# Windowed attention with parallel top-two routed experts over normalized tokens

A Trainium2 kernel in raw Bass, and a series of changes to it. Each change is traced through the code, then its result is given.

The kernel normalizes the tokens, computes router logits, and sorts each token's two copies into `routed` by expert with indirect stores. The main loop then runs `NE` times `UE` turns, and each turn handles one 128-token attention tile and one 256-row expert unit. TensorE does transposes and matmuls into `S`, `M`, `FM` and `HB`. ScalarE and VectorE evacuate these banks and split values into high and low `F32R` parts, while GpSimd normalizes q and k and stages `xs`; a last loop gathers the expert rows and adds them with their weights. The five engine programs are ordered only by counting semaphores, and `scratch` serves several phases under different views.

## The inputs

The reference program's inputs, by name, type and shape:

~~~text
L0_attn_x: float32 [8, 1024, 256]
L0_attn_wq: float32 [256, 256]
L0_attn_bq: float32 [256]
L0_attn_wk: float32 [256, 256]
L0_attn_bk: float32 [256]
L0_attn_wv: float32 [256, 256]
L0_attn_bv: float32 [256]
L0_attn_wo: float32 [256, 256]
L0_attn_bo: float32 [256]
L0_attn_qn_w: float32 [16]
L0_attn_kn_w: float32 [16]
L0_ffn_Wr: float32 [8, 256]
L0_ffn_W1: float32 [8, 256, 1024]
L0_ffn_W2: float32 [8, 1024, 256]
~~~

## The kernel

This version passes the check below.

~~~python
import concourse.bass as bass
from concourse import mybir
from contextlib import ExitStack
P = 128
def attention_and_experts(nc, x, wq, bq, wk, bk, wv, bv, wo, bo, qn_w, kn_w, Wr, W1, W2, out):
    F32, F32R, BF16, I32 = mybir.dt.float32, mybir.dt.float32r, mybir.dt.bfloat16, mybir.dt.int32
    ALU = mybir.AluOpType
    ACT = mybir.ActivationFunctionType
    AX = mybir.AxisListType
    B, T, D = x.shape
    NE, _, FF = W1.shape
    TOPK = 2
    H, WIN = 16, 64
    DH = D // H
    N = B * T
    NT = N // P
    TB = T // P
    DC = D // P
    FCH = FF // P
    ROWS = N * TOPK
    UNIT = ROWS // NT
    US = UNIT // P
    UE = (ROWS // NE) // UNIT
    assert TB == UE and B == NE and WIN * 2 == P
    HP = 4
    NP = H // 2
    NU = HP * 2 * DC
    G4 = 4
    NG = NT // G4
    LN_EPS, RMS_EPS = 1e-5, 1.1920928955078125e-07
    NEG = -1.0e30
    xt = x.rearrange("b t d -> (b t) d").rearrange("(n p) d -> p n d", p=P)
    ot = out.rearrange("b t d -> (b t) d").rearrange("(n p) d -> p n d", p=P)
    routed = nc.dram_tensor("routed_rows", [ROWS + UNIT, D], F32).ap()
    expert_out = nc.dram_tensor("expert_rows", [ROWS, D], F32).ap()
    routed_t = routed.rearrange("(n p) d -> p n d", p=P)
    expert_t = expert_out.rearrange("(n p) d -> p n d", p=P)
    W1v = W1.rearrange("e (c p) f -> p e c f", p=P)
    W2v = W2.rearrange("e (f p) d -> p e f d", p=P)
    ctx = ExitStack()
    with ctx:
        def sb(name, shape, dt=F32):
            return ctx.enter_context(nc.sbuf_tensor(name, shape, dt))
        def sem(name):
            return ctx.enter_context(nc.semaphore(name))
        xn_all = sb("xn_all", [P, NT + 2, D])
        scratch = sb("scratch", [P, 2 * NU, P])
        e_sb, pT_sb = scratch[:, 0:NU, :], scratch[:, NU:, :]
        raw = sb("raw", [P, 2, 1024])
        w1h, w1l = sb("w1h", [P, DC, FF], F32R), sb("w1l", [P, DC, FF], F32R)
        w2h, w2l = sb("w2h", [P, FCH, D], F32R), sb("w2l", [P, FCH, D], F32R)
        wqkvh, wqkvl = sb("wqkvh", [P, DC, 3 * D], F32R), sb("wqkvl", [P, DC, 3 * D], F32R)
        woh, wol = sb("woh", [P, DC, D], F32R), sb("wol", [P, DC, D], F32R)
        masks = sb("masks", [P, 2, 2, P], BF16)
        ident = sb("ident", [P, P])
        identb = sb("identb", [P, P], BF16)
        upper = sb("upper", [P, P], BF16)
        onesb = sb("onesb", [P, P], BF16)
        wrT = sb("wrT", [P, DC, NE])
        qkv_bias = sb("qkv_bias", [P, 3 * D])
        bo_b = sb("bo_b", [P, D])
        nw = sb("nw", [P, 2, DH])
        qw = sb("qw", [P, DH])
        minus_half = sb("minus_half", [P, 1])
        xs = sb("xs", [P, D])
        xTh, xTl = sb("xTh", [P, DC, P], F32R), sb("xTl", [P, DC, P], F32R)
        qkb = sb("qkb", [P, 2 * D])
        sq = sb("sq", [P, 2 * D])[:, :]
        ss = sb("ss", [P, 2 * H])
        rms = sb("rms", [P, 2 * H])
        qT = sb("qT", [P, NP, 2, 2, WIN], F32R)
        kT = sb("kT", [P, NP, WIN + P], F32R)
        v0, v1 = sb("v0", [P, D]), sb("v1", [P, D])
        at = sb("at", [P, D])
        aTh, aTl = sb("aTh", [P, DC, P], F32R), sb("aTl", [P, DC, P], F32R)
        nmax = sb("nmax", [P, NU])
        lsum = sb("lsum", [P, NU])
        rl = sb("rl", [P, NU])
        xres = sb("xres", [P, D])
        xg = sb("xg", [P, US, D])
        gTh, gTl = sb("gTh", [P, DC, UNIT], F32R), sb("gTl", [P, DC, UNIT], F32R)
        hf = sb("hf", [P, 2, 2 * UNIT])
        hh, hl = sb("hh", [P, FCH, UNIT], F32R), sb("hl", [P, FCH, UNIT], F32R)
        ysb = sb("ysb", [P, US, D])
        wr_sb = xres[0:NE, :]
        logits = xg[:, :, :].rearrange("p n (t e) -> p (n t) e", e=NE)
        stats = sb("stats", [P, G4, 6])
        mv = sb("mv", [P, G4, 2])
        rstd = sb("rstd", [P, G4])
        wtop = sb("wtop", [P, TOPK, NT + 2 * G4])
        pidx = sb("pidx", [P, TOPK, NT + 2 * G4], I32)
        ist = sb("ist", [P, 2, TOPK, G4], I32)
        wst = sb("wst", [P, 2, TOPK, G4])
        flat = scratch[:, :, :].rearrange("p u k -> p (u k)")
        xin = flat[:, 0:2 * G4 * D].rearrange("p (s n d) -> p s n d", s=2, d=D)
        xs4 = flat[:, 2048:2048 + G4 * D].rearrange("p (n d) -> p n d", d=D)
        xT4 = flat[:, 3072:3072 + G4 * D].rearrange("p (n c t) -> p n c t", c=DC, t=P)
        def arr(k):
            return flat[:, k * 512:(k + 1) * 512]
        qk4 = e_sb[:, :, :].rearrange("p u k -> p (u k)").rearrange("p (s h x y d) -> p s h x y d", s=2, h=H, x=2, y=2)
        xst = flat[:, 2048:2048 + 2 * G4 * D].rearrange("p (s n d) -> p s n d", s=2, d=D)
        gath = flat[:, 0:2 * G4 * TOPK * D].rearrange("p (s n k d) -> p s n k d", s=2, k=TOPK, d=D)
        ost = raw[:, :, :].rearrange("p s (n d) -> p s n d", d=D)
        S = ctx.enter_context(nc.psum_tensor("scores_ps", [P, HP, 512], F32))
        M = ctx.enter_context(nc.psum_tensor("attn_ps", [P, 512], F32))
        FM = ctx.enter_context(nc.psum_tensor("ffn_ps", [P, 512], F32))
        HB = ctx.enter_context(nc.psum_tensor("hidden_ps", [P, 2, 512], F32))
        names = """pool_held dve_held const_loaded weights_loaded const_made attn_hi attn_split raw_loaded0 raw_loaded1
            w_hi w_split pool_step dve_step xin_loaded0 xin_loaded1 stats_ready rstd_ready
            xs4_ready xn_kept x4_ps x4T_ready logit_ps logit_ready wr_ps sel_ready prefix_ps
            gap_ready gap_exp staged scattered0 scattered1 pad_ready pad_written
            xs_ready xT_ps xT_ready qk_ps qk_biased sq_ready ss_ready qw_ready qkn_ready v_ps v_ready
            qk4_hi qk4_ready qkT_ps khalo_ready qkT_even qkT_odd s_ps max_ready exp_done pT_ps pT_low
            pT_high pv_ps at_ready aT_ps aTh_ready aT_ready o_ps acc_done xres_loaded xres_ready
            xg_loaded gT_ps gTh_ready gT_ready h_ps h_evicted h_split y_ps y_evicted y_stored
            idx_staged gathered0 gathered1 combined stored0 stored1""".split()
        s = {n: sem(n) for n in names}
        raw_loaded = [s["raw_loaded0"], s["raw_loaded1"]]
        xin_loaded = [s["xin_loaded0"], s["xin_loaded1"]]
        scattered = [s["scattered0"], s["scattered1"]]
        gathered = [s["gathered0"], s["gathered1"]]
        stored = [s["stored0"], s["stored1"]]
        PIECES = 4
        N_CONST = 4 + 2 + 1
        GROUP_DMAS = G4 * TOPK
        def f32(ap):
            return ap.bitcast(F32)
        def w_piece(e, k):
            if k < 2:
                return W1v[:, bass.ds(e, 1), k, :]
            return W2v[:, bass.ds(e, 1), 4 * (k - 2):4 * (k - 1), :]
        def w_part(h1, h2, k):
            if k < 2:
                return h1[:, k, :]
            return h2[:, 4 * (k - 2):4 * (k - 1), :].rearrange("p f d -> p (f d)")
        def start(engine, name, by=1):
            engine.sem_inc(s[name], by)
        block = ctx.enter_context(nc.Block())
        @block.sync
        def _(sp):
            def load(dst, src):
                sp.dma_start(dst, src).then_inc(s["const_loaded"], 16)
            start(sp, "y_stored", 16)
            for r in range(2):
                start(sp, f"stored{r}", 16)
            for k, w in enumerate((wq, wk, wv, wo)):
                sp.dma_start(raw[:, :, k * D:(k + 1) * D],
                             w.rearrange("(c p) n -> p c n", p=P)).then_inc(s["weights_loaded"], 16)
            for k, b in enumerate((bq, bk, bv)):
                load(qkv_bias[:, k * D:(k + 1) * D], b.rearrange("(o n) -> o n", o=1).to_broadcast([P, D]))
            load(bo_b[:, :], bo.rearrange("(o n) -> o n", o=1).to_broadcast([P, D]))
            for k, w in enumerate((qn_w, kn_w)):
                load(nw[:, k, :], w.rearrange("(o n) -> o n", o=1).to_broadcast([P, DH]))
            load(wr_sb, Wr)
            with sp.Fori(0, NG // 2) as g2:
                for r in range(2):
                    sp.wait_ge(s["xs4_ready"], g2 * 2 + r + 1)
                    sp.dma_start(xin[:, r], xt[:, bass.ds(g2 * 2 * G4 + r * G4, G4), :]
                                 ).then_inc(xin_loaded[r], 16)
            sp.wait_ge(s["pad_ready"], 1)
            sp.dma_start(routed_t[:, NT * US:(NT + 1) * US, :], ysb[:, :, :]).then_inc(s["pad_written"], 16)
            def load_piece(e, k):
                sp.dma_start(raw[:, k % 2, :], w_piece(e, k)).then_inc(raw_loaded[k % 2], 16)
            sp.wait_ge(s["attn_split"], 2)
            load_piece(0, 0)
            load_piece(0, 1)
            for k in range(PIECES):
                sp.wait_ge(s["w_split"], k + 1)
                load_piece(k // 2, (k + 2) % PIECES)
            for r in range(2):
                sp.wait_ge(scattered[r], 16 * GROUP_DMAS * (NG // 2))
            sp.wait_ge(s["pad_written"], 16)
            sp.dma_start(xg[:, :, :], routed_t[:, 0:US, :]).then_inc(s["xg_loaded"], 16)
            with sp.Fori(0, NE) as e:
                def turn(i, last):
                    sp.wait_ge(s["gT_ps"], i + 1)
                    sp.dma_start(xg[:, :, :], routed_t[:, bass.ds((i + 1) * US, US), :]
                                 ).then_inc(s["xg_loaded"], 16)
                    sp.wait_ge(s["acc_done"], i + 1)
                    sp.dma_start(xres[:, :], xt[:, bass.ds(i, 1), :]).then_inc(s["xres_loaded"], 16)
                    if last:
                        for k in range(2):
                            sp.wait_ge(s["w_split"], (e + 1) * PIECES + k + 1)
                            load_piece((e + 1) % NE, k + 2)
                    sp.wait_ge(s["y_evicted"], i + 2)
                    sp.dma_start(expert_t[:, bass.ds(i * US, US), :], ysb[:, :, :]).then_inc(s["y_stored"], 16)
                    if last:
                        for k in range(2):
                            sp.wait_ge(s["w_split"], (e + 1) * PIECES + k + 3)
                            load_piece((e + 2) % NE, k)
                with sp.Fori(0, UE - 1) as j:
                    turn(e * UE + j, False)
                turn(e * UE + (UE - 1), True)
            with sp.Fori(0, NG // 2) as g2:
                for r in range(2):
                    sp.wait_ge(s["combined"], g2 * 2 + r + 1)
                    sp.dma_start(ot[:, bass.ds(g2 * 2 * G4 + r * G4, G4), :], ost[:, r]).then_inc(stored[r], 16)
            for r in range(2):
                sp.wait_ge(stored[r], 16 * (NG // 2 + 1))
                sp.wait_ge(raw_loaded[r], 16 * (2 * NE + 3))
            sp.wait_ge(s["xg_loaded"], 16 * (NT + 1))
        @block.gpsimd
        def _(pool):
            steps = [0]
            def step(ins, base=0):
                steps[0] += 1
                ins.then_inc(s["pool_step"], 1)
                pool.wait_ge(s["pool_step"], base + steps[0])
            def wait(name, value):
                pool.wait_ge(s[name], value)
                pool.sem_inc(s["pool_held"], 1)
            start(pool, "xn_kept")
            nc.gpsimd.memset(minus_half[:, :], -0.5)
            nc.gpsimd.memset(onesb[:, :], 1.0)
            nc.gpsimd.memset(upper[:, :], 1.0)
            nc.gpsimd.memset(masks[:, :, :, :], 0.0)
            step(nc.gpsimd.memset(ident[:, :], 0.0))
            step(nc.gpsimd.affine_select(out=ident[:, :], in_=ident[:, :], pattern=[[-1, P]], base=0,
                                         compare_op=ALU.not_equal, fill=1.0, channel_multiplier=1))
            nc.gpsimd.tensor_copy(identb[:, :], ident[:, :])
            nc.gpsimd.affine_select(out=upper[:, :], in_=upper[:, :], pattern=[[1, P]], base=0,
                                    compare_op=ALU.is_gt, fill=0.0, channel_multiplier=-1)
            for h in range(2):
                m = masks[h * WIN:(h + 1) * WIN, :, :, :].rearrange("p j a c -> p (j a) c")
                step(nc.gpsimd.affine_select(out=m, in_=m, pattern=[[0, 4], [1, P]], base=0,
                                             compare_op=ALU.is_gt, fill=NEG, channel_multiplier=-1))
                step(nc.gpsimd.affine_select(out=m, in_=m, pattern=[[0, 4], [-1, P]], base=WIN,
                                             compare_op=ALU.is_ge, fill=NEG, channel_multiplier=1))
                m0 = masks[h * WIN:(h + 1) * WIN, 0, 0, :]
                step(nc.gpsimd.affine_select(out=m0, in_=m0, pattern=[[1, P]], base=-WIN,
                                             compare_op=ALU.is_ge, fill=NEG, channel_multiplier=0))
            nc.gpsimd.memset(xn_all[:, NT:, :], 0.0).then_inc(s["const_made"], 1)
            base0 = steps[0]
            with pool.Fori(0, NG) as g:
                wait("stats_ready", g + 1)
                steps[0] = 0
                step(nc.gpsimd.tensor_scalar(rstd[:, :], mv[:, :, 1], LN_EPS, None, ALU.add), base0 + g)
                nc.gpsimd.tensor_tensor(rstd[:, :], rstd[:, :], minus_half[:, :].to_broadcast([P, G4]),
                                        ALU.pow).then_inc(s["rstd_ready"], 1)
                wait("xs4_ready", g + 3)
                nc.gpsimd.tensor_copy(xn_all[:, bass.ds(g * G4, G4), :], xs4).then_inc(s["xn_kept"], 1)
            base0 += NG
            def stage(t):
                if not (isinstance(t, int) and t == 0):
                    wait("xT_ps", t)
                nc.gpsimd.tensor_copy(xs[:, :], xn_all[:, bass.ds(t, 1), :]).then_inc(s["xs_ready"], 1)
            def rms_norm(t, base):
                pool.wait_ge(s["qk_biased"], t + 1)
                nc.gpsimd.tensor_tensor(sq, qkb[:, :], qkb[:, :], ALU.mult).then_inc(s["sq_ready"], 1)
                wait("ss_ready", t + 1)
                step(nc.gpsimd.tensor_scalar(rms[:, :], ss[:, :], 1.0 / DH, RMS_EPS, ALU.mult, ALU.add), base)
                step(nc.gpsimd.tensor_tensor(rms[:, :], rms[:, :], minus_half[:, :].to_broadcast([P, 2 * H]),
                                             ALU.pow), base)
                pool.wait_ge(s["qw_ready"], t + 1)
                q3 = qkb[:, :].rearrange("p (h d) -> p h d", d=DH)
                nc.gpsimd.tensor_tensor(q3, q3, rms[:, :].unsqueeze(2).to_broadcast([P, 2 * H, DH]),
                                        ALU.mult).then_inc(s["qkn_ready"], 1)
            steps[0] = 0
            stage(0)
            rms_norm(0, base0)
            stage(1)
            base0 += 2
            with pool.Fori(0, NG // 2) as g2:
                for r in range(2):
                    wait("staged", g2 * 2 + r + 1)
                    for n in range(G4):
                        for k in range(TOPK):
                            nc.gpsimd.indirect_dma_start(
                                out=routed[0:ROWS, :], out_offset=bass.IndirectOffsetOnAxis(ap=ist[:, r, k, n:n + 1], axis=0),
                                in_=xst[:, r, n, :], in_offset=None).then_inc(scattered[r], 16)
            with pool.Fori(0, NT) as i:
                steps[0] = 0
                wait("s_ps", i + 1)
                nc.gpsimd.tensor_copy(kT[:, :, 0:WIN], f32(kT[:, :, P:P + WIN])).then_inc(s["khalo_ready"], 1)
                wait("xres_loaded", (i + 1) * 16)
                nc.gpsimd.tensor_tensor(xres[:, :], xres[:, :], bo_b[:, :], ALU.add).then_inc(s["xres_ready"], 1)
                rms_norm(i + 1, base0 + i * 2)
                stage(i + 2)
            pool.wait_ge(s["acc_done"], NT + 1)
            pool.wait_ge(s["y_stored"], 16 * (NT + 1))
            with pool.Fori(0, NG // 2) as g2:
                for r in range(2):
                    wait("idx_staged", g2 * 2 + r + 1)
                    for n in range(G4):
                        for k in range(TOPK):
                            nc.gpsimd.indirect_dma_start(
                                out=gath[:, r, n, k, :], out_offset=None, in_=expert_out[:, :],
                                in_offset=bass.IndirectOffsetOnAxis(ap=ist[:, r, k, n:n + 1], axis=0)
                            ).then_inc(gathered[r], 16)
        @block.scalar
        def _(act):
            def copy(dst, src, **kw):
                return nc.scalar.activation(dst, src, ACT.Copy, **kw)
            start(act, "h_evicted", 2)
            act.wait_ge(s["weights_loaded"], 4 * 16)
            for c in range(DC):
                copy(wqkvh[:, c, :], raw[:, c, 0:3 * D])
                copy(woh[:, c, :], raw[:, c, 3 * D:4 * D]).then_inc(s["attn_hi"], 1)
            act.wait_ge(s["wr_ps"], 1)
            copy(wrT[:, :, :], M[:, 0:DC * NE].rearrange("p (c e) -> p c e", e=NE)).then_inc(s["logit_ready"], 1)
            with act.Fori(0, NG) as g:
                act.wait_ge(s["x4_ps"], g + 2)
                copy(xT4.rearrange("p n c t -> p (n c t)"),
                     S[:, 0:2, :].rearrange("p b c -> p (b c)")).then_inc(s["x4T_ready"], 1)
                act.wait_ge(s["logit_ps"], g + 1)
                copy(xg[:, :, :].rearrange("p n d -> p (n d)")[:, bass.ds(g * (G4 * NE), G4 * NE)],
                     M[:, 0:G4 * NE]).then_inc(s["logit_ready"], 1)
            act.wait_ge(s["gap_ready"], 1)
            nc.scalar.activation(arr(6)[:, 0:NT], arr(5)[:, 0:NT], ACT.Exp).then_inc(s["gap_exp"], 1)
            def parts_hi(t):
                act.wait_ge(s["qkn_ready"], t + 1)
                for k in range(2):
                    src = qkb[:, k * D:(k + 1) * D].rearrange("p (h d) -> p h d", d=DH).unsqueeze(2).to_broadcast([P, H, 2, DH])
                    dst = qk4[:, 0, :, 0, :, :] if k == 0 else qk4[:, 1, :, :, 0, :]
                    copy(dst.bitcast(F32R), src).then_inc(s["qk4_hi"], 1)
            def keep_qk(t):
                for k in range(2):
                    act.wait_ge(s["qkT_ps"], t * 2 + 1 + k)
                    if k == 0:
                        for eo in range(2):
                            h = slice(eo * WIN, (eo + 1) * WIN)
                            copy(qT[h, 0:HP, :, eo, :], S[h, 0, :].rearrange("p (n a w) -> p n a w", a=2, w=WIN))
                    else:
                        if not isinstance(t, int):
                            act.wait_ge(s["khalo_ready"], t)
                        copy(kT[:, 0:HP, WIN:WIN + P], S[:, 2, :].rearrange("p (n k) -> p n k", k=P)
                             ).then_inc(s["qkT_even"], 1)
            def rows_hi(t):
                act.wait_ge(s["gT_ps"], t + 1)
                copy(gTh[:, :, :].rearrange("p c r -> p (c r)"), HB[:, 0, :]).then_inc(s["gTh_ready"], 1)
            def weights_hi(e, k):
                act.wait_ge(raw_loaded[k % 2], (e * 2 + k // 2 + 1) * 16)
                copy(w_part(w1h, w2h, k), raw[:, k % 2, :]).then_inc(s["w_hi"], 1)
            def gelu(u, q):
                act.wait_ge(s["h_ps"], u * 4 + q + 1)
                act.wait_ge(s["h_split"], u * 4 + q + 1)
                nc.scalar.activation(hf[:, q % 2, :], HB[:, q % 2, :], ACT.Gelu)
                nc.scalar.activation(hh[:, 2 * q:2 * q + 2, :], HB[:, q % 2, :].rearrange("p (n r) -> p n r", n=2),
                                     ACT.Gelu).then_inc(s["h_evicted"], 1)
            for k in range(PIECES):
                weights_hi(0, k)
            parts_hi(0)
            keep_qk(0)
            rows_hi(0)
            for q in range(4):
                gelu(0, q)
            with act.Fori(0, NE) as e:
                def turn(i, last):
                    if last:
                        weights_hi(e + 1, 0)
                        weights_hi(e + 1, 1)
                    rows_hi(i + 1)
                    act.wait_ge(s["max_ready"], i + 1)
                    for u in range(NU):
                        jj, ag = u // 4, u % 4
                        ex = nc.scalar.activation(e_sb[:, u, :], S[:, jj, ag * P:(ag + 1) * P], ACT.Exp,
                                                  bias=nmax[:, u:u + 1], accum_out=lsum[:, u:u + 1])
                        if u % (NU // 2) == NU // 2 - 1:
                            ex.then_inc(s["exp_done"], 1)
                    act.wait_ge(s["pT_ps"], i * 2 + 2)
                    copy(pT_sb[:, NU // 2:, :].rearrange("p u k -> p (u k)"), S[:, 2:4, :].rearrange("p b c -> p (b c)")
                         ).then_inc(s["pT_high"], 1)
                    gelu(i + 1, 0)
                    parts_hi(i + 1)
                    gelu(i + 1, 1)
                    if last:
                        act.wait_ge(s["y_ps"], i + 1)
                        weights_hi(e + 1, 2)
                        weights_hi(e + 1, 3)
                    act.wait_ge(s["aT_ps"], i + 1)
                    copy(aTh[:, :, :].rearrange("p c t -> p (c t)"), M[:, D:2 * D]).then_inc(s["aTh_ready"], 1)
                    gelu(i + 1, 2)
                    keep_qk(i + 1)
                    gelu(i + 1, 3)
                with act.Fori(0, UE - 1) as j:
                    turn(e * UE + j, False)
                turn(e * UE + (UE - 1), True)
        @block.vector
        def _(dve):
            V = nc.vector
            steps = [0]
            def step(ins, base=0):
                steps[0] += 1
                ins.then_inc(s["dve_step"], 1)
                dve.wait_ge(s["dve_step"], base + steps[0])
            start(dve, "xs4_ready", 2)
            start(dve, "h_split", 2)
            start(dve, "acc_done")
            start(dve, "y_evicted")
            V.memset(v1[:, :], 0.0)
            V.memset(f32(kT[:, :, :]), 0.0)
            V.memset(f32(qT[:, :, :, :, :]), 0.0)
            V.memset(pidx[:, :, NT:], 0)
            V.memset(wtop[:, :, NT:], 0.0)
            V.memset(ysb[:, :, :], 0.0).then_inc(s["pad_ready"], 1)
            for c in range(DC):
                dve.wait_ge(s["attn_hi"], c + 1)
                V.tensor_tensor(wqkvl[:, c, :], raw[:, c, 0:3 * D], f32(wqkvh[:, c, :]), ALU.subtract)
                V.tensor_tensor(wol[:, c, :], raw[:, c, 3 * D:4 * D], f32(woh[:, c, :]),
                                ALU.subtract).then_inc(s["attn_split"], 1)
            dve.wait_ge(s["const_made"], 1)
            dve.wait_ge(s["const_loaded"], 16 * N_CONST)
            step(V.tensor_tensor(qw[:, :], nw[:, 0, :], nw[:, 1, :], ALU.mult))
            step(V.tensor_scalar(qw[:, :], qw[:, :], DH ** -0.5, None, ALU.mult))
            with dve.Fori(0, NG // 2) as g2:
                for r in range(2):
                    g = g2 * 2 + r
                    dve.wait_ge(xin_loaded[r], (g2 + 1) * 16)
                    for n in range(G4):
                        last = V.bn_stats(stats[:, n, :], xin[:, r, n, :])
                    last.then_inc(s["dve_step"], 1)
                    dve.wait_ge(s["dve_step"], g + (2 + 1))
                    dve.sem_inc(s["dve_held"], 1)
                    for n in range(G4):
                        last = V.bn_aggr(mv[:, n, :], stats[:, n, :])
                    last.then_inc(s["stats_ready"], 1)
                    dve.wait_ge(s["rstd_ready"], g + 1)
                    dve.wait_ge(s["xn_kept"], g + 1)
                    dve.wait_ge(s["x4_ps"], g + 1)
                    for n in range(G4):
                        last = V.tensor_scalar(xs4[:, n, :], xin[:, r, n, :], mv[:, n, 0:1], rstd[:, n:n + 1],
                                               ALU.subtract, ALU.mult)
                    last.then_inc(s["xs4_ready"], 1)
            base = 2 + NG
            def hi_lo_x(t):
                dve.wait_ge(s["xT_ps"], t + 1)
                ps = M[:, 0:D].rearrange("p (c k) -> p c k", k=P)
                step(V.tensor_copy(xTh[:, :, :], ps), cur[0])
                V.tensor_tensor(xTl[:, :, :], ps, f32(xTh[:, :, :]), ALU.subtract).then_inc(s["xT_ready"], 1)
            def bias_qk(t):
                dve.wait_ge(s["qk_ps"], t + 1)
                V.tensor_tensor(qkb[:, :], M[:, :], qkv_bias[:, 0:2 * D], ALU.add).then_inc(s["qk_biased"], 1)
            def square_sums(t):
                dve.wait_ge(s["sq_ready"], t + 1)
                V.tensor_reduce(ss[:, :], sq.rearrange("p (h d) -> p h d", d=DH), AX.X,
                                ALU.add).then_inc(s["ss_ready"], 1)
                q3 = qkb[:, 0:D].rearrange("p (h d) -> p h d", d=DH)
                V.tensor_tensor(q3, q3, qw[:, :].unsqueeze(1).to_broadcast([P, H, DH]), ALU.mult).then_inc(s["qw_ready"], 1)
            def parts_lo(t):
                for k in range(2):
                    dve.wait_ge(s["qk4_hi"], t * 2 + k + 1)
                    src = qkb[:, k * D:(k + 1) * D].rearrange("p (h d) -> p h d", d=DH).unsqueeze(2).to_broadcast([P, H, 2, DH])
                    hi = qk4[:, 0, :, 0, :, :] if k == 0 else qk4[:, 1, :, :, 0, :]
                    lo = qk4[:, 0, :, 1, :, :] if k == 0 else qk4[:, 1, :, :, 1, :]
                    V.tensor_tensor(lo.bitcast(F32R), src, hi, ALU.subtract).then_inc(s["qk4_ready"], 1)
            def keep_qk(t):
                for k in range(2):
                    dve.wait_ge(s["qkT_ps"], t * 2 + 1 + k)
                    if k == 0:
                        for eo in range(2):
                            h = slice(eo * WIN, (eo + 1) * WIN)
                            V.tensor_copy(qT[h, HP:NP, :, eo, :], S[h, 1, :].rearrange("p (n a w) -> p n a w", a=2, w=WIN))
                    else:
                        if not isinstance(t, int):
                            dve.wait_ge(s["khalo_ready"], t)
                        V.tensor_copy(kT[:, HP:NP, WIN:WIN + P], S[:, 3, :].rearrange("p (n k) -> p n k", k=P)
                                      ).then_inc(s["qkT_odd"], 1)
            def values(t):
                dve.wait_ge(s["v_ps"], t + 1)
                bv_b = qkv_bias[:, 2 * D:3 * D]
                step(V.tensor_copy(v0[0:WIN, :], v1[WIN:P, :]), cur[0])
                V.tensor_tensor(v0[WIN:P, :], M[0:WIN, 0:D], bv_b[0:WIN, :], ALU.add)
                V.tensor_tensor(v1[:, :], M[:, 0:D], bv_b, ALU.add).then_inc(s["v_ready"], 1)
            def rows_lo(t):
                dve.wait_ge(s["gTh_ready"], t + 1)
                V.tensor_tensor(gTl[:, :, :].rearrange("p c r -> p (c r)"), HB[:, 0, :],
                                f32(gTh[:, :, :].rearrange("p c r -> p (c r)")), ALU.subtract).then_inc(s["gT_ready"], 1)
            def weights_lo(e, k):
                dve.wait_ge(s["w_hi"], e * PIECES + k + 1)
                V.tensor_tensor(w_part(w1l, w2l, k), raw[:, k % 2, :], f32(w_part(w1h, w2h, k)),
                                ALU.subtract).then_inc(s["w_split"], 1)
            def split(u, q):
                dve.wait_ge(s["h_evicted"], u * 4 + q + 3)
                V.tensor_tensor(hl[:, 2 * q:2 * q + 2, :], hf[:, q % 2, :].rearrange("p (n r) -> p n r", n=2),
                                f32(hh[:, 2 * q:2 * q + 2, :]), ALU.subtract).then_inc(s["h_split"], 1)
            steps[0] = 0
            cur = [base]
            hi_lo_x(0)
            dve.wait_ge(s["logit_ready"], NG + 1)
            dve.wait_ge(s["xn_kept"], NG + 1)
            L = logits
            rank = arr(0).rearrange("p (n e) -> p n e", e=NE)
            tmp = arr(1).rearrange("p (n e) -> p n e", e=NE)
            top = [arr(2).rearrange("p (n e) -> p n e", e=NE), arr(3).rearrange("p (n e) -> p n e", e=NE)]
            step(V.memset(arr(0), 0.0), base)
            for o in range(NE):
                if o:
                    step(V.tensor_tensor(tmp[:, :, 0:o], L[:, :, o:o + 1].to_broadcast([P, NT, o]), L[:, :, 0:o],
                                         ALU.is_gt), base)
                if o < NE - 1:
                    step(V.tensor_tensor(tmp[:, :, o + 1:NE], L[:, :, o:o + 1].to_broadcast([P, NT, NE - 1 - o]),
                                         L[:, :, o + 1:NE], ALU.is_ge), base)
                step(V.memset(tmp[:, :, o:o + 1], 0.0), base)
                step(V.tensor_tensor(rank, rank, tmp, ALU.add), base)
            for k in range(TOPK):
                step(V.tensor_scalar(top[k], rank, float(k), None, ALU.is_equal), base)
            sel = arr(4)[:, 0:256].bitcast(BF16).rearrange("p (e n) -> p e n", e=NE)
            V.tensor_scalar(sel.rearrange("p e n -> p n e"), rank, float(TOPK) - 0.5, None,
                            ALU.is_lt).then_inc(s["sel_ready"], 1)
            bias_qk(0)
            lt = [arr(5)[:, 64 * (k + 1):64 * (k + 2)] for k in range(TOPK)]
            for k in range(TOPK):
                step(V.tensor_tensor(tmp, top[k], L, ALU.mult), base)
                step(V.tensor_reduce(lt[k], tmp, AX.X, ALU.add), base)
            V.tensor_tensor(arr(5)[:, 0:NT], lt[1], lt[0], ALU.subtract).then_inc(s["gap_ready"], 1)
            dve.wait_ge(s["gap_exp"], 1)
            eB = arr(6)[:, 0:NT]
            step(V.tensor_scalar(arr(6)[:, 64:128], eB, 1.0, None, ALU.add), base)
            step(V.reciprocal(wtop[:, 0, 0:NT], arr(6)[:, 64:128]), base)
            V.tensor_tensor(wtop[:, 1, 0:NT], wtop[:, 0, 0:NT], eB, ALU.mult)
            square_sums(0)
            dve.wait_ge(s["prefix_ps"], 1)
            ones512 = arr(0)
            step(V.memset(ones512, 1.0), base)
            step(V.tensor_tensor_scan(arr(7), ones512, S[:, 1, :], 0.0, ALU.mult, ALU.add), base)
            step(V.tensor_tensor(arr(7), arr(7), S[:, 1, :], ALU.subtract), base)
            step(V.tensor_tensor(arr(7), arr(7), S[:, 0, :], ALU.add), base)
            pos = arr(7).rearrange("p (e n) -> p n e", e=NE)
            for k in range(TOPK):
                step(V.tensor_tensor(tmp, top[k], pos, ALU.mult), base)
                step(V.tensor_reduce(lt[k], tmp, AX.X, ALU.add), base)
                step(V.tensor_copy(pidx[:, k, 0:NT], lt[k]), base)
            def stage_rows(g, r):
                V.tensor_copy(ist[:, r, :, :], pidx[:, :, bass.ds(g * G4, G4)])
                V.tensor_copy(xst[:, r], xn_all[:, bass.ds(g * G4, G4), :]).then_inc(s["staged"], 1)
            for r in range(2):
                stage_rows(r, r)
            for k in range(PIECES):
                weights_lo(0, k)
            values(0)
            parts_lo(0)
            keep_qk(0)
            with dve.Fori(1, NG // 2) as g2:
                for r in range(2):
                    dve.wait_ge(scattered[r], g2 * (16 * GROUP_DMAS))
                    stage_rows(g2 * 2 + r, r)
            rows_lo(0)
            for q in range(4):
                split(0, q)
            hi_lo_x(1)
            base += steps[0]
            PER = 1 + 1 + 1
            with dve.Fori(0, NE) as e:
                def turn(i, last):
                    cur[0] = i * PER + base
                    steps[0] = 0
                    dve.wait_ge(s["s_ps"], i + 1)
                    V.tensor_reduce(nmax[:, :], S[:, :, :].rearrange("p j (u k) -> p (j u) k", k=P), AX.X, ALU.max,
                                    negate=True).then_inc(s["max_ready"], 1)
                    bias_qk(i + 1)
                    if last:
                        weights_lo(e + 1, 0)
                        weights_lo(e + 1, 1)
                    rows_lo(i + 1)
                    square_sums(i + 1)
                    dve.wait_ge(s["y_ps"], i + 1)
                    dve.wait_ge(s["y_stored"], (i + 1) * 16)
                    V.tensor_copy(ysb[:, :, :].rearrange("p n d -> p (n d)"), FM[:, :]).then_inc(s["y_evicted"], 1)
                    dve.wait_ge(s["pT_ps"], i * 2 + 1)
                    V.tensor_copy(pT_sb[:, 0:NU // 2, :].rearrange("p u k -> p (u k)"),
                                  S[:, 0:2, :].rearrange("p b c -> p (b c)")).then_inc(s["pT_low"], 1)
                    dve.wait_ge(s["exp_done"], i * 2 + 2)
                    step(V.reciprocal(rl[:, :], lsum[:, :]), cur[0])
                    split(i + 1, 0)
                    parts_lo(i + 1)
                    dve.wait_ge(s["pv_ps"], i + 1)
                    for a in range(2):
                        for eo in range(2):
                            q = slice(eo * WIN, (eo + 1) * WIN)
                            src = M[q, :].rearrange("p (j a g e d) -> p j a g e d", j=HP, a=2, g=DC, e=2)[:, :, a, :, eo, :]
                            inv = rl[q, :].rearrange("p (j a g) -> p j a g", j=HP, a=2)[:, :, a, :]
                            dst = at[a * WIN:(a + 1) * WIN, :].rearrange("p (g j e d) -> p j g e d", g=DC, j=HP, e=2)[:, :, :, eo, :]
                            out_h = V.tensor_tensor(dst, src, inv.unsqueeze(3).to_broadcast([WIN, HP, DC, DH]), ALU.mult)
                    out_h.then_inc(s["at_ready"], 1)
                    split(i + 1, 1)
                    dve.wait_ge(s["aTh_ready"], i + 1)
                    V.tensor_tensor(aTl[:, :, :].rearrange("p c t -> p (c t)"), M[:, D:2 * D],
                                    f32(aTh[:, :, :].rearrange("p c t -> p (c t)")), ALU.subtract).then_inc(s["aT_ready"], 1)
                    keep_qk(i + 1)
                    dve.wait_ge(s["o_ps"], i + 1)
                    dve.wait_ge(s["xres_ready"], i + 1)
                    V.tensor_tensor(xn_all[:, bass.ds(i, 1), :], M[:, 0:D].unsqueeze(1), xres[:, :].unsqueeze(1),
                                    ALU.add).then_inc(s["acc_done"], 1)
                    split(i + 1, 2)
                    values(i + 1)
                    hi_lo_x(i + 2)
                    if last:
                        weights_lo(e + 1, 2)
                        weights_lo(e + 1, 3)
                    split(i + 1, 3)
                    assert steps[0] == PER
                with dve.Fori(0, UE - 1) as j:
                    turn(e * UE + j, False)
                turn(e * UE + (UE - 1), True)
            base += PER * NT
            def stage_idx(g, r):
                V.tensor_copy(ist[:, r, :, :], pidx[:, :, bass.ds(g * G4, G4)])
                V.tensor_copy(wst[:, r, :, :], wtop[:, :, bass.ds(g * G4, G4)]).then_inc(s["idx_staged"], 1)
            for r in range(2):
                stage_idx(r, r)
                dve.wait_ge(raw_loaded[r], 16 * (2 * NE + 3))
            with dve.Fori(0, NG // 2) as g2:
                for r in range(2):
                    g = g2 * 2 + r
                    dve.wait_ge(gathered[r], (g2 + 1) * (16 * GROUP_DMAS))
                    dve.wait_ge(stored[r], (g2 + 1) * 16)
                    for n in range(G4):
                        last = V.scalar_tensor_tensor(ost[:, r, n:n + 1, :], gath[:, r, n, 0:1, :], wst[:, r, 0, n:n + 1],
                                                      xn_all[:, bass.ds(g * G4 + n, 1), :], ALU.mult, ALU.add)
                    last.then_inc(s["dve_step"], 1)
                    dve.wait_ge(s["dve_step"], g + (base + 1))
                    for n in range(G4):
                        last = V.scalar_tensor_tensor(ost[:, r, n, :], gath[:, r, n, 1, :], wst[:, r, 1, n:n + 1],
                                                      ost[:, r, n, :], ALU.mult, ALU.add)
                    last.then_inc(s["combined"], 1)
                    dve.wait_ge(s["combined"], g + 1)
                    stage_idx(g + 2, r)
        @block.tensor
        def _(pe):
            MM = nc.tensor.matmul
            def split_product(dst, ah, al, bh, bl, n, start=True, stop=True):
                for c in range(n):
                    for k, (a, b) in enumerate(((ah, bh), (al, bh), (ah, bl))):
                        last = MM(dst, a(c), b(c), start=(start and c == 0 and k == 0), stop=(stop and c == n - 1 and k == 2))
                return last
            start(pe, "x4_ps")
            pe.wait_ge(s["const_made"], 1)
            pe.wait_ge(s["const_loaded"], 16 * N_CONST)
            for c in range(DC):
                last = nc.tensor.transpose(M[:, c * NE:(c + 1) * NE], wr_sb[:, c * P:(c + 1) * P], ident[0:NE, 0:NE])
            last.then_inc(s["wr_ps"], 1)
            with pe.Fori(0, NG) as g:
                pe.wait_ge(s["xs4_ready"], g + 3)
                for n in range(G4):
                    for c in range(DC):
                        k = n * DC + c
                        last = nc.tensor.transpose(S[:, k // 4, (k % 4) * P:(k % 4 + 1) * P], xs4[:, n, c * P:(c + 1) * P], ident[:, :])
                last.then_inc(s["x4_ps"], 1)
                pe.wait_ge(s["x4T_ready"], g + 1)
                pe.wait_ge(s["logit_ready"], g + 1)
                for n in range(G4):
                    for c in range(DC):
                        last = MM(M[:, n * NE:(n + 1) * NE], xT4[:, n, c, :], wrT[:, c, :], start=(c == 0), stop=(c == DC - 1))
                last.then_inc(s["logit_ps"], 1)
            def transpose_x(t):
                pe.wait_ge(s["xs_ready"], t + 1)
                for c in range(DC):
                    last = nc.tensor.transpose(M[:, c * P:(c + 1) * P], xs[:, c * P:(c + 1) * P], ident[:, :])
                last.then_inc(s["xT_ps"], 1)
            pe.wait_ge(s["logit_ready"], NG + 1)
            transpose_x(0)
            pe.wait_ge(s["sel_ready"], 1)
            sel = arr(4)[:, 0:256].bitcast(BF16)
            MM(S[:, 0, :], upper[:, :], sel, start=True, stop=True)
            MM(S[:, 1, :], onesb[:, :], sel, start=True, stop=True).then_inc(s["prefix_ps"], 1)
            def project_qk(t):
                pe.wait_ge(s["xT_ready"], t + 1)
                split_product(M[:, :], lambda c: xTh[:, c, :], lambda c: xTl[:, c, :],
                              lambda c: wqkvh[:, c, 0:2 * D], lambda c: wqkvl[:, c, 0:2 * D], DC).then_inc(s["qk_ps"], 1)
            def project_v(t):
                split_product(M[:, 0:D], lambda c: xTh[:, c, :], lambda c: xTl[:, c, :],
                              lambda c: wqkvh[:, c, 2 * D:3 * D], lambda c: wqkvl[:, c, 2 * D:3 * D], DC).then_inc(s["v_ps"], 1)
            def transpose_rows(t):
                pe.wait_ge(s["xg_loaded"], (t + 1) * 16)
                if not isinstance(t, int):
                    pe.wait_ge(s["h_evicted"], t * 4 + 1)
                for c in range(DC):
                    for n in range(US):
                        k = c * US + n
                        last = nc.tensor.transpose(HB[:, 0, k * P:(k + 1) * P], xg[:, n, c * P:(c + 1) * P], ident[:, :])
                last.then_inc(s["gT_ps"], 1)
            def transpose_qk(t):
                for k in range(2):
                    pe.wait_ge(s["qk4_ready"], t * 2 + k + 1)
                    for n in range(NP):
                        last = nc.tensor.transpose(S[:, 2 * k + n // HP, (n % HP) * P:(n % HP + 1) * P],
                                                   e_sb[:, k * NP + n, :], ident[:, :])
                    last.then_inc(s["qkT_ps"], 1)
            HIDDEN = 2 * DC * 3
            def hidden_product(q, n):
                f, c, k = 2 * q + n // (DC * 3), n // 3 % DC, n % 3
                return MM(HB[:, q % 2, (f % 2) * UNIT:(f % 2 + 1) * UNIT],
                          (w1h, w1l, w1h)[k][:, c, f * P:(f + 1) * P], (gTh, gTh, gTl)[k][:, c, :],
                          start=(c == 0 and k == 0), stop=(c == DC - 1 and k == 2))
            def hidden(u, q, n0=0, n1=HIDDEN):
                if n0 == 0:
                    pe.wait_ge(s["h_evicted"], u * 4 + q + 1)
                for n in range(n0, n1):
                    last = hidden_product(q, n)
                if n1 == HIDDEN:
                    last.then_inc(s["h_ps"], 1)
            def expert(n):
                return split_product(FM[:, n * D:(n + 1) * D],
                                     lambda c: hh[:, c, n * P:(n + 1) * P], lambda c: hl[:, c, n * P:(n + 1) * P],
                                     lambda c: w2h[:, c, :], lambda c: w2l[:, c, :], FCH)
            pe.wait_ge(s["attn_split"], 2)
            project_qk(0)
            pe.wait_ge(s["qk_biased"], 1)
            project_v(0)
            transpose_qk(0)
            transpose_rows(0)
            pe.wait_ge(s["w_split"], 2)
            pe.wait_ge(s["gT_ready"], 1)
            for q in range(4):
                hidden(0, q)
            pe.wait_ge(s["v_ready"], 1)
            transpose_x(1)
            with pe.Fori(0, NE) as e:
                def turn(j, last_turn):
                    i = e * UE + j
                    pe.wait_ge(s["qkT_even"], i + 1)
                    pe.wait_ge(s["qkT_odd"], i + 1)
                    for jj in range(HP):
                        kind = 0 if isinstance(j, int) and j == 0 else 1
                        MM(S[:, jj, :], identb[:, :], masks[:, kind, :, :].unsqueeze(2).to_broadcast([P, 2, DC, P]),
                           start=True, stop=False)
                    for a in range(2):
                        for g in range(DC):
                            for jj in range(HP):
                                ag = a * DC + g
                                last = MM(S[:, jj, ag * P:(ag + 1) * P],
                                          qT[:, g * HP + jj, a, :, :].rearrange("p e w -> p (e w)"),
                                          kT[:, g * HP + jj, a * WIN:a * WIN + P], start=False, stop=(ag == 3))
                    last.then_inc(s["s_ps"], 1)
                    project_qk(i + 1)
                    transpose_rows(i + 1)
                    pe.wait_ge(s["h_split"], i * 4 + 6)
                    pe.wait_ge(s["w_split"], e * PIECES + 4)
                    pe.wait_ge(s["y_evicted"], i + 1)
                    expert(0)
                    expert(1).then_inc(s["y_ps"], 1)
                    def transpose_exp(half):
                        pe.wait_ge(s["exp_done"], i * 2 + half + 1)
                        for u in range(half * NU // 2, (half + 1) * NU // 2):
                            last = nc.tensor.transpose(S[:, u // 4, (u % 4) * P:(u % 4 + 1) * P], e_sb[:, u, :], ident[:, :])
                        last.then_inc(s["pT_ps"], 1)
                    transpose_exp(0)
                    if last_turn:
                        pe.wait_ge(s["w_split"], (e + 1) * PIECES + 2)
                    pe.wait_ge(s["gT_ready"], i + 2)
                    hidden(i + 1, 0)
                    transpose_exp(1)
                    pe.wait_ge(s["qk_biased"], i + 2)
                    pe.wait_ge(s["h_evicted"], (i + 1) * 4 + 2)
                    for half in range(2):
                        pe.wait_ge(s[("pT_low", "pT_high")[half]], i + 1)
                        for u in range(half * NU // 2, (half + 1) * NU // 2):
                            jj, a, g = u // 4, (u // 2) % 2, u % 2
                            cols = slice(g * P + jj * 32, g * P + jj * 32 + 32)
                            if u % 4 != 3:
                                hid = hidden_product(1, u - u // 4)
                            last = MM(M[:, u * 32:(u + 1) * 32], pT_sb[:, u, :], (v0, v1)[a][:, cols], start=True, stop=True)
                            if u == NU - 2:
                                hid.then_inc(s["h_ps"], 1)
                    last.then_inc(s["pv_ps"], 1)
                    hidden(i + 1, 2)
                    pe.wait_ge(s["at_ready"], i + 1)
                    for c in range(DC):
                        last = nc.tensor.transpose(M[:, D + c * P:D + (c + 1) * P], at[:, c * P:(c + 1) * P], ident[:, :])
                    last.then_inc(s["aT_ps"], 1)
                    transpose_qk(i + 1)
                    pe.wait_ge(s["aT_ready"], i + 1)
                    split_product(M[:, 0:D], lambda c: aTh[:, c, :], lambda c: aTl[:, c, :],
                                  lambda c: woh[:, c, :], lambda c: wol[:, c, :], DC).then_inc(s["o_ps"], 1)
                    hidden(i + 1, 3, 0, HIDDEN // 2)
                    pe.wait_ge(s["acc_done"], i + 2)
                    project_v(i + 1)
                    hidden(i + 1, 3, HIDDEN // 2, HIDDEN)
                    pe.wait_ge(s["v_ready"], i + 2)
                    transpose_x(i + 2)
                turn(0, False)
                with pe.Fori(1, UE - 1) as j:
                    turn(j, False)
                turn(UE - 1, True)
_INS = ["L0_attn_x", "L0_attn_wq", "L0_attn_bq", "L0_attn_wk", "L0_attn_bk", "L0_attn_wv", "L0_attn_bv", "L0_attn_wo",
        "L0_attn_bo", "L0_attn_qn_w", "L0_attn_kn_w", "L0_ffn_Wr", "L0_ffn_W1", "L0_ffn_W2"]
def kernel(**inputs):
    import numpy as _np
    import concourse.bacc as _bacc
    from concourse import mybir as _mybir
    from concourse.bass_utils import run_bass_kernel_spmd as _run
    nc = _bacc.Bacc("TRN2", target_bir_lowering=False, num_devices=1)
    arrays, args = {}, []
    for name in _INS:
        a = _np.ascontiguousarray(inputs[name])
        arrays[f"in_{name}_dram"] = a
        args.append(nc.dram_tensor(f"in_{name}_dram", a.shape, _mybir.dt.from_np(a.dtype), kind="ExternalInput").ap())
    shape = tuple(inputs["L0_attn_x"].shape)
    args.append(nc.dram_tensor("out_0_dram", shape, _mybir.dt.float32, kind="ExternalOutput").ap())
    attention_and_experts(nc, *args)
    r = _run(nc, [arrays], core_ids=[0])
    return r.results[0]["out_0_dram"]
~~~

## The check

Each version is built for the chip and then run in the instruction-level simulator with its race detector on. The run must end, and the outputs must be finite and agree with the reference within bounds. A version can fail by a data race (a PSUM bank conflict among them), a semaphore race, a deadlock, NaN or inf, wrong values, a read of memory that it has not written, or a refusal by the build. The simulator fills memory that was never written with NaN and refuses most reads of bytes that still belong to an earlier tile.

## Change 1, to the kernel above

~~~diff
--- before.py
+++ after.py
@@ -424,7 +424,7 @@
             base = 2 + NG
             def hi_lo_x(t):
                 dve.wait_ge(s["xT_ps"], t + 1)
-                ps = M[:, 0:D].rearrange("p (c k) -> p c k", k=P)
+                ps = FM[:, 0:D].rearrange("p (c k) -> p c k", k=P)
                 step(V.tensor_copy(xTh[:, :, :], ps), cur[0])
                 V.tensor_tensor(xTl[:, :, :], ps, f32(xTh[:, :, :]), ALU.subtract).then_inc(s["xT_ready"], 1)
             def bias_qk(t):
@@ -443,22 +443,21 @@
                     hi = qk4[:, 0, :, 0, :, :] if k == 0 else qk4[:, 1, :, :, 0, :]
                     lo = qk4[:, 0, :, 1, :, :] if k == 0 else qk4[:, 1, :, :, 1, :]
                     V.tensor_tensor(lo.bitcast(F32R), src, hi, ALU.subtract).then_inc(s["qk4_ready"], 1)
-            def keep_qk(t):
-                for k in range(2):
-                    dve.wait_ge(s["qkT_ps"], t * 2 + 1 + k)
-                    if k == 0:
-                        for eo in range(2):
-                            h = slice(eo * WIN, (eo + 1) * WIN)
-                            V.tensor_copy(qT[h, HP:NP, :, eo, :], S[h, 1, :].rearrange("p (n a w) -> p n a w", a=2, w=WIN))
-                    else:
-                        if not isinstance(t, int):
-                            dve.wait_ge(s["khalo_ready"], t)
-                        V.tensor_copy(kT[:, HP:NP, WIN:WIN + P], S[:, 3, :].rearrange("p (n k) -> p n k", k=P)
-                                      ).then_inc(s["qkT_odd"], 1)
+            def keep_q(t):
+                dve.wait_ge(s["qkT_ps"], t * 2 + 1)
+                for eo in range(2):
+                    h = slice(eo * WIN, (eo + 1) * WIN)
+                    V.tensor_copy(qT[h, HP:NP, :, eo, :], S[h, 1, :].rearrange("p (n a w) -> p n a w", a=2, w=WIN))
+            def keep_k(t):
+                dve.wait_ge(s["qkT_ps"], t * 2 + 2)
+                if not isinstance(t, int):
+                    dve.wait_ge(s["khalo_ready"], t)
+                V.tensor_copy(kT[:, HP:NP, WIN:WIN + P], S[:, 3, :].rearrange("p (n k) -> p n k", k=P)
+                              ).then_inc(s["qkT_odd"], 1)
             def values(t):
-                dve.wait_ge(s["v_ps"], t + 1)
                 bv_b = qkv_bias[:, 2 * D:3 * D]
                 step(V.tensor_copy(v0[0:WIN, :], v1[WIN:P, :]), cur[0])
+                dve.wait_ge(s["v_ps"], t + 1)
                 V.tensor_tensor(v0[WIN:P, :], M[0:WIN, 0:D], bv_b[0:WIN, :], ALU.add)
                 V.tensor_tensor(v1[:, :], M[:, 0:D], bv_b, ALU.add).then_inc(s["v_ready"], 1)
             def rows_lo(t):
@@ -529,7 +528,8 @@
                 weights_lo(0, k)
             values(0)
             parts_lo(0)
-            keep_qk(0)
+            keep_q(0)
+            keep_k(0)
             with dve.Fori(1, NG // 2) as g2:
                 for r in range(2):
                     dve.wait_ge(scattered[r], g2 * (16 * GROUP_DMAS))
@@ -576,11 +576,12 @@
                     dve.wait_ge(s["aTh_ready"], i + 1)
                     V.tensor_tensor(aTl[:, :, :].rearrange("p c t -> p (c t)"), M[:, D:2 * D],
                                     f32(aTh[:, :, :].rearrange("p c t -> p (c t)")), ALU.subtract).then_inc(s["aT_ready"], 1)
-                    keep_qk(i + 1)
+                    keep_q(i + 1)
                     dve.wait_ge(s["o_ps"], i + 1)
                     dve.wait_ge(s["xres_ready"], i + 1)
                     V.tensor_tensor(xn_all[:, bass.ds(i, 1), :], M[:, 0:D].unsqueeze(1), xres[:, :].unsqueeze(1),
                                     ALU.add).then_inc(s["acc_done"], 1)
+                    keep_k(i + 1)
                     split(i + 1, 2)
                     values(i + 1)
                     hi_lo_x(i + 2)
@@ -645,9 +646,8 @@
             def transpose_x(t):
                 pe.wait_ge(s["xs_ready"], t + 1)
                 for c in range(DC):
-                    last = nc.tensor.transpose(M[:, c * P:(c + 1) * P], xs[:, c * P:(c + 1) * P], ident[:, :])
+                    last = nc.tensor.transpose(FM[:, c * P:(c + 1) * P], xs[:, c * P:(c + 1) * P], ident[:, :])
                 last.then_inc(s["xT_ps"], 1)
-            pe.wait_ge(s["logit_ready"], NG + 1)
             transpose_x(0)
             pe.wait_ge(s["sel_ready"], 1)
             sel = arr(4)[:, 0:256].bitcast(BF16)
@@ -703,7 +703,6 @@
             pe.wait_ge(s["gT_ready"], 1)
             for q in range(4):
                 hidden(0, q)
-            pe.wait_ge(s["v_ready"], 1)
             transpose_x(1)
             with pe.Fori(0, NE) as e:
                 def turn(j, last_turn):
@@ -722,6 +721,7 @@
                                           qT[:, g * HP + jj, a, :, :].rearrange("p e w -> p (e w)"),
                                           kT[:, g * HP + jj, a * WIN:a * WIN + P], start=False, stop=(ag == 3))
                     last.then_inc(s["s_ps"], 1)
+                    pe.wait_ge(s["v_ready"], i + 1)
                     project_qk(i + 1)
                     transpose_rows(i + 1)
                     pe.wait_ge(s["h_split"], i * 4 + 6)
@@ -754,6 +754,8 @@
                                 hid.then_inc(s["h_ps"], 1)
                     last.then_inc(s["pv_ps"], 1)
                     hidden(i + 1, 2)
+                    pe.wait_ge(s["y_evicted"], i + 2)
+                    transpose_x(i + 2)
                     pe.wait_ge(s["at_ready"], i + 1)
                     for c in range(DC):
                         last = nc.tensor.transpose(M[:, D + c * P:D + (c + 1) * P], at[:, c * P:(c + 1) * P], ident[:, :])
@@ -766,8 +768,6 @@
                     pe.wait_ge(s["acc_done"], i + 2)
                     project_v(i + 1)
                     hidden(i + 1, 3, HIDDEN // 2, HIDDEN)
-                    pe.wait_ge(s["v_ready"], i + 2)
-                    transpose_x(i + 2)
                 turn(0, False)
                 with pe.Fori(1, UE - 1) as j:
                     turn(j, False)
~~~

This change moves the x transposes from `M` to `FM`, issues `transpose_x(i + 2)` earlier, splits VectorE's `keep_qk`, and moves or drops waits on `v_ready`, `v_ps` and `logit_ready`. Two things are to be checked: whether ScalarE's last logit read of `M` precedes `project_qk(0)`, and whether `project_v(i + 1)` finishes reading `xTh` and `xTl` before `hi_lo_x(i + 2)` rewrites them.

ScalarE's last logit copy, g = 15 of `NG` = 16, reads `M[:, 0:G4 * NE]` and raises `logit_ready` to 17, the `wrT` copy having given the first count. TensorE no longer awaits 17 before `transpose_x(0)`, but that now writes `FM`, and `hi_lo_x(0)` reads `FM`. TensorE's next line is `pe.wait_ge(s["sel_ready"], 1)`, and VectorE raises `sel_ready` only behind `dve.wait_ge(s["logit_ready"], NG + 1)`. `project_qk(0)` comes later on TensorE, so its writes to `M` follow the copy.

`project_v(i + 1)` raises `v_ps` to i + 2 on its last matmul. `values(i + 1)` now copies `v1` to `v0` first, yet still waits for i + 2 before reading `M`, and `hi_lo_x(i + 2)` stands after it on VectorE. The rewrite of `xTh` and `xTl` follows the matmuls.

The early `transpose_x(i + 2)` waits for `y_evicted` at i + 2, which the copy of this turn's `FM` supplies. The `v_ready` wait at i + 1 keeps `project_qk(i + 1)` behind the reads of `M` in `values(i)`.

Verdict: it passes the check.

Result: the version passed the check.

## Change 2, on top of change 1

~~~diff
--- before.py
+++ after.py
@@ -694,6 +694,7 @@
                                      lambda c: hh[:, c, n * P:(n + 1) * P], lambda c: hl[:, c, n * P:(n + 1) * P],
                                      lambda c: w2h[:, c, :], lambda c: w2l[:, c, :], FCH)
             pe.wait_ge(s["attn_split"], 2)
+            pe.wait_ge(s["logit_ready"], NG + 1)
             project_qk(0)
             pe.wait_ge(s["qk_biased"], 1)
             project_v(0)
@@ -754,8 +755,6 @@
                                 hid.then_inc(s["h_ps"], 1)
                     last.then_inc(s["pv_ps"], 1)
                     hidden(i + 1, 2)
-                    pe.wait_ge(s["y_evicted"], i + 2)
-                    transpose_x(i + 2)
                     pe.wait_ge(s["at_ready"], i + 1)
                     for c in range(DC):
                         last = nc.tensor.transpose(M[:, D + c * P:D + (c + 1) * P], at[:, c * P:(c + 1) * P], ident[:, :])
@@ -768,6 +767,8 @@
                     pe.wait_ge(s["acc_done"], i + 2)
                     project_v(i + 1)
                     hidden(i + 1, 3, HIDDEN // 2, HIDDEN)
+                    pe.wait_ge(s["v_ready"], i + 2)
+                    transpose_x(i + 2)
                 turn(0, False)
                 with pe.Fori(1, UE - 1) as j:
                     turn(j, False)
~~~

This change adds a `logit_ready` wait before `project_qk(0)` and moves `transpose_x(i + 2)` to the end of the turn, behind `v_ready` instead of `y_evicted`. Two things are to be checked: whether the `v_ready` wait implies that `FM` has been copied to `ysb` before `transpose_x(i + 2)` writes it, and whether `hi_lo_x(i + 2)` has read `FM` before the next turn's `expert(0)`.

In VectorE's turn i the copy of `FM` into `ysb` raises `y_evicted`. `values(i + 1)` comes later in the same turn, and its last instruction raises `v_ready` to i + 2. The Trainium skill, on its page "PSUM — Partial Sum Buffer", states that VectorE's queue is strict FIFO, and between the two instructions stand two `step` waits, on the reciprocal and on the copy into `v0`. `v_ready` at i + 2 therefore implies that `FM` was copied out. TensorE reaches this wait after `project_v(i + 1)`, which supplies the `v_ps` count that `values(i + 1)` needs, so the wait can be met.

`transpose_x(i + 2)` raises `xT_ps` to i + 3, the count `hi_lo_x(i + 2)` awaits. The second of its two reads of `FM` raises `xT_ready` to i + 3. In turn i + 1, `project_qk(i + 2)` waits for exactly i + 3 and stands ahead of `expert(0)`, so both reads precede the overwrite. The added `logit_ready` wait asks for 17, which one `wrT` copy and sixteen logit copies reach.

Verdict: it passes the check.

Result: the version passed the check.

## Change 3, to the kernel above

~~~diff
--- before.py
+++ after.py
@@ -754,6 +754,8 @@
                                 hid.then_inc(s["h_ps"], 1)
                     last.then_inc(s["pv_ps"], 1)
                     hidden(i + 1, 2)
+                    pe.wait_ge(s["y_evicted"], i + 2)
+                    transpose_x(i + 2)
                     pe.wait_ge(s["at_ready"], i + 1)
                     for c in range(DC):
                         last = nc.tensor.transpose(M[:, D + c * P:D + (c + 1) * P], at[:, c * P:(c + 1) * P], ident[:, :])
@@ -766,8 +768,6 @@
                     pe.wait_ge(s["acc_done"], i + 2)
                     project_v(i + 1)
                     hidden(i + 1, 3, HIDDEN // 2, HIDDEN)
-                    pe.wait_ge(s["v_ready"], i + 2)
-                    transpose_x(i + 2)
                 turn(0, False)
                 with pe.Fori(1, UE - 1) as j:
                     turn(j, False)
~~~

This change issues `transpose_x(i + 2)` right after `hidden(i + 1, 2)`, behind a `y_evicted` wait, instead of at the turn's end behind `v_ready`. Two things are to be checked: whether VectorE has read the attention products in `M` before `transpose_x(i + 2)` writes there, and whether the transposed x stays in `M[:, 0:D]` until `hi_lo_x(i + 2)` reads it.

Sixteen products fill all 512 columns of `M` before `pv_ps` reaches i + 1. VectorE, behind `dve.wait_ge(s["pv_ps"], i + 1)`, reads them in four instructions into `at` and then raises `at_ready`. `transpose_x(i + 2)` now stands before TensorE's wait on `at_ready`. Its own waits are `y_evicted` at i + 2, raised by the copy of `FM`, and `xs_ready` at i + 3, which depends on `bias_qk(i + 1)` and `square_sums(i + 1)`. VectorE issues all of these ahead of its `pv_ps` wait. TensorE can thus write `M[:, 0:D]` while VectorE reads the products. The Trainium skill, on "PSUM — Partial Sum Buffer", calls a write and a read by two engines in one bank and quadrant a collision; here columns 0 to 255 are overwritten too.

The transposed x does not survive either: the output projection and `project_v(i + 1)` both write `M[:, 0:D]` before `hi_lo_x(i + 2)`, which follows `values(i + 1)`. That loss comes later in the turn, so the unordered read of the products in turn 0 is met first.

Verdict: it fails with a data race.

Result: the version failed with a data race.

~~~text
PsumBankConflict: PSUM bank conflict (core 0): DVE READ(attn_ps) and the earlier PE WRITE(attn_ps) both use PSUM bank 4, partitions 0-31, and nothing orders them: the earlier instruction is PE instruction #492 and engine DVE is only synchronized with PE instructions through #478. Two engines may not access one 2048-byte PSUM bank within the same 32-partition quadrant at the same time, reads included and whether or not their bytes overlap (here partitions 0-127 on PE and 0-63 on DVE): the bank is one single-ported RAM per partition and the hardware does not arbitrate. On trn2 the NEFF runs to completion and NRT reports TRAINIUM_NC_ERROR_TYPE_PSUM_COLLISION (NRT_EXEC_COMPLETED_WITH_ERR, code 1004), a colliding read can return corrupted data and a colliding Activation or DVE write is mostly dropped; measured for every pairing of a PE write, an Activation read or write and a DVE read or write in one block, clean across quadrants and across banks. Order the two with a semaphore wait, or put them on different banks. (neuron-cc's scheduler fences such pairs, in a pass concourse does not run; Tile serializes the accesses to each PSUM bank.)
[cut]
~~~
